# A change to a kernel

A Trainium2 kernel in raw Bass. Each change is traced through the code before it is run; then its result is given, and at the end why.

## The inputs

From the reference program:

~~~python
kernel_name = 'mk_xattn_ffn_d1_seqx_r4_625a29'
~~~

The reference program's inputs, by name, type and shape:

~~~text
x: float32 [4, 1024, 256]
ctx_1024: float32 [4, 154, 256]
L0_xattn_Wq: float32 [256, 256]
L0_xattn_Wk: float32 [256, 256]
L0_xattn_Wv: float32 [256, 256]
L0_xattn_Wp: float32 [256, 256]
L0_xattn_bp: float32 [256]
L0_xattn_ln_g: float32 [16]
L0_xattn_ln_b: float32 [16]
L0_ffn_W_r: float32 [256, 256]
L0_ffn_W_k: float32 [256, 256]
L0_ffn_W_v: float32 [256, 256]
L0_ffn_mu_r: float32 [256]
L0_ffn_mu_k: float32 [256]
~~~

## The kernel

This version passes the check below. Parts that the changes do not touch are left out, as marked.

~~~python
from contextlib import ExitStack
import numpy as np
import concourse.bass as bass
from concourse import mybir
ALU = mybir.AluOpType
ACT = mybir.ActivationFunctionType
F32 = mybir.dt.float32
F32R = mybir.dt.float32r
I32 = mybir.dt.int32
AX_X = mybir.AxisListType.X
P = 128
B, N, C = 4, 1024, 256
M, H, D = 154, 16, 16
SCALE = 8.0 / D
EPS = 1e-5
T = 512
BLOCKS = B * N // T
J = T // P
KC = C // P
G = H // 2
GROUPS = H // 4
M0, M1 = P, M - P
SLOT = 32
KPAD = M + 6
ROW_HI, ROW_HI2, ROW_LO, ROW_ONE, ROW_MAX, ROWS = 0, 32, 64, 96, 98, 102
WQ, WK, WV, WP, FR, FK, FV = range(7)
NW = 7
AUX_MU_R, AUX_MU_K, AUX_G, AUX_B, AUX_BP, AUX_ID = 0, 2, 4, 20, 36, 36 + C
AUX = AUX_ID + P
def wait(eng, sem, value):
    if isinstance(value, int) and value <= 0:
        return
    eng.wait_ge(sem, value)
class Steps:
    def __init__(self, eng, sem, before):
        self.eng, self.sem, self.before, self.n = eng, sem, before, 0
    def then(self, ins):
        self.n += 1
        ins.then_inc(self.sem, 1)
        self.eng.wait_ge(self.sem, self.before + self.n)
def xattn_ffn(nc, x, context, weights, aux, out):
    x_rows = x.rearrange("(t j p) c -> t p j c", j=J, p=P)
    out_rows = out.rearrange("(t j p) c -> t p j c", j=J, p=P)
    with ExitStack() as stack:
        def sb(name, shape, dt=F32):
            return stack.enter_context(nc.sbuf_tensor(name, shape, dt))
        def ps(name, shape):
            return stack.enter_context(nc.psum_tensor(name, shape, F32))
        def sem(name):
            return stack.enter_context(nc.semaphore(name))
# ... lines 51 to 72 left out
        x_in = sb("x_in", [P, 2, J, C])
# ... lines 74 to 92 left out
        on = sb("on", [P, J, C])
# ... lines 94 to 104 left out
        ps_w = ps("ps_w", [P, 2, T])
        def sems(text):
            return [sem(name) for name in text.split()]
        aux_in, wq_in, wkv_in, w_rest_in, cx_in, x_landed, zeroed, centred, w_steps = sems(
            "aux_in wq_in wkv_in w_rest_in cx_in x_landed zeroed centred w_steps")
        kp_ready, kf_copied, v_copied, k0_steps, pk_steps, k_products, k_scaled, k_steps, ks_ready = sems(
            "kp_ready kf_copied v_copied k0_steps pk_steps k_products k_scaled k_steps ks_ready")
        kt_ready, kt_copied, keys_odd = sems("kt_ready kt_copied keys_odd")
        mv1_ready, rs1_ready, xn1_ready, x1t_ready, x1t_copied = sems("mv1_ready rs1_ready xn1_ready x1t_ready x1t_copied")
        q_ready, q_squared, q_steps, qn_ready = sems("q_ready q_squared q_steps qn_ready")
# ... lines 115 to 123 left out
        ln1_steps, ln2_steps, p1_steps, p2_steps, xk_begun, xr_begun, xk_ready, xr_ready = sems(
            "ln1_steps ln2_steps p1_steps p2_steps xk_begun xr_begun xk_ready xr_ready")
        k2_ready, relu_ready, kact_ready = sems("k2_ready relu_ready kact_ready")
        r_ready, tanh_ready, gate_ready, kv2_ready, gated, out_ready, stored, last_ready, last_stored = sems(
            "r_ready tanh_ready gate_ready kv2_ready gated out_ready stored last_ready last_stored")
        ZEROED = 14
        Q_STEPS = 12
        KP_STEPS = 3
        QH, KH = J * H, 2 * H
        UNITS = 2 * J
        EXPS = 5 * GROUPS
        block = stack.enter_context(nc.Block())
        def rounds(eng, one_round):
            one_round(0, 0, 0, False, True)
            with eng.Fori(0, (BLOCKS - 2) // 2) as i:
                one_round(2 * i + 1, i + 1, 1, True, True)
                one_round(2 * i + 2, i + 1, 0, True, True)
            one_round(BLOCKS - 1, B, 1, True, False)
        @block.sync
        def _(sp):
            def load_x(t, par):
                sp.dma_start(x_in[:, par], x_rows[t]).then_inc(x_landed, 16)
            def load_context(b):
                if not (isinstance(b, int) and b == 0):
                    wait(sp, kp_ready, 2 * b)
                sp.dma_start(cx[:, :, 0:M], context[b]).then_inc(cx_in, 16)
            def copy_keys(b):
                wait(sp, o_ready, GROUPS * 2 * b)
                sp.dma_start(kb[0:ROWS, 1].bitcast(F32), kb[0:ROWS, 0].bitcast(F32)).then_inc(keys_odd, 16)
                sp.dma_start(kr[0:ROWS, 1].bitcast(F32), kr[0:ROWS, 0].bitcast(F32)).then_inc(keys_odd, 16)
                sp.dma_start(vm[:, 1], vm[:, 0]).then_inc(keys_odd, 16)
# ... lines 155 to 163 left out
            def place_maxima(t, par, gr):
                wait(sp, ct_copied, GROUPS * t + gr + 1)
                for g in range(2):
                    sp.dma_start(xq[ROW_MAX:ROWS, par, 2 * gr + g, :].bitcast(F32),
                                 ct[4 * g:4 * g + 4, :]).then_inc(max_placed[g], 16)
            def one_round(t, b, par, finish, prepare):
                if prepare:
                    load_x(t + 1, 1 - par)
                    if par == 1:
                        load_context(b)
                if par == 0:
                    copy_keys(b)
                place_maxima(t, par, 1)
                place_maxima(t, par, 2)
                if prepare:
                    stack_queries(t + 1, 1 - par)
                place_maxima(t, par, 3)
                if prepare:
                    place_maxima(t + 1, 1 - par, 0)
            load_x(0, 0)
            sp.dma_start(aux_sb[:, :], aux).then_inc(aux_in, 16)
            sp.wait_ge(zeroed, 1)
            load_context(0)
            stack_queries(0, 0)
# ... lines 188 to 195 left out
        def _(pe):
            reader = [[], []]
            def free(hf):
                for sem_, count in reader[hf]:
                    wait(pe, sem_, count)
            def transpose_tiles(src, hf, done):
                for j in range(J):
                    last = pe.transpose(ps_w[:, hf, P * j:P * j + P], src[:, j, P * hf:P * hf + P], ident)
                last.then_inc(done, 1)
# ... lines 205 to 218 left out
            def x1_transposed(t):
                pe.wait_ge(xn1_ready, t + 1)
                for hf in range(2):
                    free(hf)
                    transpose_tiles(xn, hf, x1t_ready)
                    reader[hf] = [(x1t_copied, 2 * t + hf + 1)]
            def queries(t, hf):
                pe.wait_ge(x1t_copied, 2 * (t + 1))
                free(hf)
                project_rows(x1t, WQ, hf, q_ready)
                reader[hf] = [(q_squared, 2 * t + hf + 1)]
            def q_transposed(t):
                for hf in range(2):
                    free(hf)
                    pe.wait_ge(qn_ready, 2 * (t + 1))
                    transpose_tiles(qn, hf, qt_ready)
                    reader[hf] = [(ql_ready, 2 * t + hf + 1)]
            def keys(b):
                pe.wait_ge(cx_in, 16 * (b + 1))
                for ch in range(2):
                    free(ch)
                    for kc in range(KC):
                        last = pe.matmul(ps_w[:, ch, :], cx[:, kc, P * ch:P * ch + P],
                                         w[:, kc, WK:WV + 1, :].rearrange("p a b -> p (a b)"),
                                         start=(kc == 0), stop=(kc == KC - 1))
                    last.then_inc(kp_ready, 1)
                    reader[ch] = [(v_copied, b + 1)]
# ... lines 246 to 278 left out
            def maxima_transposed(m):
                pe.wait_ge(cs_ready, m + 1)
                for j in range(J):
                    last = pe.transpose(ps_b[0:8, 0, P * j:P * j + P], cs[:, j].rearrange("p g q -> p (g q)"), ident)
                last.then_inc(ct_ready, 1)
# ... lines 284 to 298 left out
            def weigh_values(t, par, gr):
                pe.wait_ge(e_ready, EXPS * t + 5 * gr + 5)
                wait(pe, on_ready, GROUPS * t + gr)
                pe.matmul(ps_o[:, :], vr[:, par, gr, :], e[:, (5 * gr + 4) % 10, :], start=True, stop=False,
                          skip_group_check=True)
                for k in range(4):
                    last = pe.matmul(ps_o[SLOT * k:SLOT * k + SLOT, :], vm[:, par, 4 * gr + k, :],
                                     e[:, (5 * gr + k) % 10, :], start=False, stop=True,
                                     skip_group_check=True)
                last.then_inc(o_ready, 1)
            def values_transposed(t, gr):
                pe.wait_ge(o_copied, GROUPS * t + gr + 1)
                for j in range(J):
                    last = pe.transpose(ps_o[:, P * j:P * j + P], osb[:, P * j:P * j + P], ident)
                last.then_inc(on_t_ready, 1)
            def o_transposed(t):
                pe.wait_ge(on_ready, GROUPS * (t + 1))
                for hf in range(2):
                    pe.wait_ge(gated, 2 * t + hf + 1)
                    transpose_tiles(on, hf, ot_ready)
                    reader[hf] = [(ot_split, 2 * t + hf + 1)]
            def out_projection(t, hf):
                free(hf)
                pe.wait_ge(ot_split, 2 * (t + 1))
                project_parts(ot, qh, wp_high, wp_low, hf, y_ready)
                reader[hf] = [(x2_ready, 2 * t + hf + 1)]
            def x2_transposed(t):
                for hf in range(2):
                    free(hf)
                    pe.wait_ge(xn2_ready, t + 1)
                    transpose_tiles(xn, hf, x2t_ready)
                    reader[hf] = [(x2t_copied, 2 * t + hf + 1)]
            def ffn_keys(t, hf):
                free(hf)
                pe.wait_ge(xk_ready, 2 * (t + 1))
                for kc in range(KC):
                    last = pe.matmul(ps_w[:, hf, :], w[:, kc, FK, P * hf:P * hf + P], xk[:, kc, :],
                                     start=(kc == 0), stop=(kc == KC - 1))
                last.then_inc(k2_ready, 1)
                reader[hf] = [(relu_ready, 2 * t + hf + 1)]
            def ffn_gate(t, hf):
                free(hf)
                pe.wait_ge(xr_ready, 2 * (t + 1))
                project_rows(xr, FR, hf, r_ready)
                reader[hf] = [(tanh_ready, 2 * t + hf + 1)]
            def ffn_values(t, hf):
                free(hf)
                pe.wait_ge(kact_ready, 2 * (t + 1))
                project_rows(xd, FV, hf, kv2_ready)
                reader[hf] = [(gated, 2 * t + hf + 3)]
            def one_round(t, b, par, finish, prepare):
                score_units(t, b, par, 1, 0, 1)
                if finish:
                    o_transposed(t - 1)
                attend(t, par, 0, 3)
                score_units(t, b, par, 1, 2, 3)
                attend(t, par, 4, 4)
                score_units(t, b, par, 1, 4, 5)
                if prepare and par == 1:
                    keys(b)
                elif finish:
                    out_projection(t - 1, 0)
                weigh_values(t, par, 0)
                score_units(t, b, par, 1, 6, 7)
                if prepare and par == 1:
                    out_projection(t - 1, 0)
                if finish:
                    out_projection(t - 1, 1)
                maxima_transposed(GROUPS * t + 1)
                if prepare:
                    x1_transposed(t + 1)
                values_transposed(t, 0)
                score_units(t, b, par, 2, 0, 1)
                if prepare:
                    queries(t + 1, 0)
                attend(t, par, 5, 7)
                if prepare:
                    queries(t + 1, 1)
                score_units(t, b, par, 2, 2, 3)
                attend(t, par, 8, 9)
                score_units(t, b, par, 2, 4, 7)
                weigh_values(t, par, 1)
                maxima_transposed(GROUPS * t + 2)
                if finish:
                    x2_transposed(t - 1)
                values_transposed(t, 1)
                score_units(t, b, par, 3, 0, 1)
                if prepare:
                    q_transposed(t + 1)
                attend(t, par, 10, 13)
                if finish:
                    ffn_keys(t - 1, 0)
                score_units(t, b, par, 3, 2, 3)
                if finish:
                    ffn_keys(t - 1, 1)
                score_units(t, b, par, 3, 4, 5)
                attend(t, par, 14, 14)
                score_units(t, b, par, 3, 6, 7)
                weigh_values(t, par, 2)
                maxima_transposed(GROUPS * t + 3)
                if prepare and par == 1:
                    keys_transposed(b, 0, 3)
                elif finish:
                    ffn_gate(t - 1, 0)
                values_transposed(t, 2)
                if prepare and par == 1:
                    keys_transposed(b, 4, 5)
                    ffn_gate(t - 1, 0)
                if finish:
                    ffn_gate(t - 1, 1)
                if prepare:
                    score_units(t + 1, b, 1 - par, 0, 0, 1)
                attend(t, par, 15, 18)
                if prepare:
                    score_units(t + 1, b, 1 - par, 0, 2, 3)
                attend(t, par, 19, 19)
                if prepare:
                    score_units(t + 1, b, 1 - par, 0, 4, 5)
                if finish:
                    ffn_values(t - 1, 0)
                if prepare:
                    score_units(t + 1, b, 1 - par, 0, 6, 7)
                weigh_values(t, par, 3)
                if prepare:
                    maxima_transposed(GROUPS * (t + 1))
                values_transposed(t, 3)
                if finish:
                    ffn_values(t - 1, 1)
            pe.wait_ge(aux_in, 16)
            x1_transposed(0)
            pe.wait_ge(centred, 1)
            keys(0)
            pe.wait_ge(centred, 2)
            for hf in range(2):
                queries(0, hf)
# ... lines 434 to 437 left out
            pe.wait_ge(wp_split, 1)
            rounds(pe, one_round)
            last = BLOCKS - 1
            o_transposed(last)
            for hf in range(2):
                free(hf)
                out_projection(last, hf)
# ... lines 445 to 452 left out
        def _(act):
# ... lines 454 to 459 left out
            def norm1(t, par):
                normalize_rows(0, t, x_in[:, par], rs1_ready, xn1_ready)
            def norm2(t):
                normalize_rows(1, t, x2, rs2_ready, xn2_ready)
            def x1_copy(t):
                for hf in range(2):
                    act.wait_ge(x1t_ready, 2 * t + hf + 1)
                    nc.scalar.activation(x1t[:, hf, :], ps_w[:, hf, :], ACT.Copy).then_inc(x1t_copied, 1)
            def q_copy(t, hf):
                act.wait_ge(q_ready, 2 * t + hf + 1)
                nc.scalar.activation(qn[:, 2 * hf:2 * hf + 2, :].rearrange("p j c -> p (j c)"),
                                     ps_w[:, hf, :], ACT.Copy)
                nc.scalar.activation(ql[:, hf, :], ps_w[:, hf, :], ACT.Square).then_inc(q_squared, 1)
            def q_high(t):
                for hf in range(2):
                    act.wait_ge(qt_ready, 2 * t + hf + 1)
                    nc.scalar.activation(qh[:, hf, :], ps_w[:, hf, :],
                                         ACT.Copy).then_inc(qh_ready, 1)
# ... lines 478 to 503 left out
            def maxima_copy(m):
                for placed in max_placed:
                    wait(act, placed, 16 * m)
                act.wait_ge(ct_ready, m + 1)
                nc.scalar.activation(ct[:, :], ps_b[0:8, 0, :], ACT.Copy).then_inc(ct_copied, 1)
            def exponentials(t, first, last):
                for n in range(first, last + 1):
                    if n % 5 == 0:
                        wait(act, o_ready, GROUPS * t + n // 5 - 1)
                    act.wait_ge(a_ready, EXPS * t + n + 1)
                    nc.scalar.activation(e[:, n % 10, :], ps_a[:, n % 3, :], ACT.Exp).then_inc(e_ready, 1)
            def o_copy(t, gr):
                act.wait_ge(o_ready, GROUPS * t + gr + 1)
                nc.scalar.activation(osb[:, :], ps_o[:, :], ACT.Copy).then_inc(o_copied, 1)
            def on_copy(t):
                for hf in range(2):
                    act.wait_ge(ot_ready, 2 * t + hf + 1)
                    nc.scalar.activation(ot[:, hf, :], ps_w[:, hf, :], ACT.Copy).then_inc(ot_copied, 1)
# ... lines 522 to 528 left out
            def scale_before(t, par, mixed, begun):
                first = KC if mixed is xr else 0
                act.wait_ge(x2t_copied, 2 * (t + 1))
                for hf in range(2):
                    nc.scalar.activation(mixed[:, hf, :], x2t[:, par, hf, 0:T], ACT.Copy,
                                         scale=rest[:, first + hf:first + hf + 1]).then_inc(begun, 1)
            def ffn_relu(t):
                for hf in range(2):
                    act.wait_ge(k2_ready, 2 * t + hf + 1)
                    nc.scalar.activation(xd[:, hf, :], ps_w[:, hf, :], ACT.Relu).then_inc(relu_ready, 1)
            def ffn_square(t):
                for hf in range(2):
                    act.wait_ge(relu_ready, 2 * t + hf + 1)
                    nc.scalar.activation(xd[:, hf, :], xd[:, hf, :], ACT.Square).then_inc(kact_ready, 1)
            def ffn_tanh(t, hf):
                if hf == 0:
                    wait(act, stored, 16 * (t + 1))
                act.wait_ge(r_ready, 2 * t + hf + 1)
                nc.scalar.activation(rt[:, 2 * hf:2 * hf + 2, :].rearrange("p j c -> p (j c)"),
                                     ps_w[:, hf, :], ACT.Tanh, scale=0.5).then_inc(tanh_ready, 1)
            def ffn_gate(t):
                act.wait_ge(tanh_ready, 2 * (t + 1))
                gate = rt[:, :, :].rearrange("p j c -> p (j c)")
                nc.scalar.activation(gate, gate, ACT.Copy, scale=0.5, bias=0.5).then_inc(gate_ready, 1)
            def one_round(t, b, par, finish, prepare):
                if finish:
                    on_copy(t - 1)
                exponentials(t, 0, 4)
                if prepare and par == 1:
                    keys_copy(b)
                if prepare:
                    norm1(t + 1, 1 - par)
                o_copy(t, 0)
                maxima_copy(GROUPS * t + 1)
                if prepare:
                    x1_copy(t + 1)
                if prepare:
                    q_copy(t + 1, 0)
                exponentials(t, 5, 7)
                if prepare:
                    q_copy(t + 1, 1)
                exponentials(t, 8, 9)
                if finish:
                    norm2(t - 1)
                o_copy(t, 1)
                maxima_copy(GROUPS * t + 2)
                if finish:
                    x2_copy(t - 1, 1 - par)
                    scale_before(t - 1, 1 - par, xk, xk_begun)
                if prepare:
                    q_high(t + 1)
                exponentials(t, 10, 12)
                if finish:
                    scale_before(t - 1, 1 - par, xr, xr_begun)
                exponentials(t, 13, 13)
                if finish:
                    ffn_relu(t - 1)
                exponentials(t, 14, 14)
                if finish:
                    ffn_square(t - 1)
                o_copy(t, 2)
                maxima_copy(GROUPS * t + 3)
                if prepare and par == 1:
                    keys_stacked(b, 0, 5)
                if finish:
                    for hf in range(2):
                        ffn_tanh(t - 1, hf)
                exponentials(t, 15, 17)
                exponentials(t, 18, 19)
                if finish:
                    ffn_gate(t - 1)
                o_copy(t, 3)
                if prepare:
                    maxima_copy(GROUPS * (t + 1))
            act.dma_start(w[:, :, WK:WV + 1, :], weights[:, :, WK:WV + 1, :]).then_inc(wkv_in, 16)
            act.dma_start(w[:, :, WQ, :], weights[:, :, WQ, :]).then_inc(wq_in, 16)
            act.dma_start(w[:, :, WV + 1:NW, :], weights[:, :, WV + 1:NW, :]).then_inc(w_rest_in, 16)
            norm1(0, 0)
            x1_copy(0)
# ... lines 608 to 610 left out
            q_high(0)
            act.wait_ge(w_rest_in, 16)
            nc.scalar.activation(wp_high[:, :, :], w[:, :, WP, :], ACT.Copy).then_inc(w_high, 1)
            keys_stacked(0, 0, 5)
            maxima_copy(0)
            rounds(act, one_round)
            last = BLOCKS - 1
            on_copy(last)
# ... lines 619 to 628 left out
        def _(dve):
            K_STEPS = 2
# ... lines 631 to 634 left out
            def guess(steps, heads_):
                v, h, y, squares = (qst[:, s, heads_] for s in (0, 1, 2, 4))
                steps.then(dve.tensor_scalar(v, squares, 1.0 / D, EPS, ALU.mult, ALU.add))
                dve.tensor_scalar(h, v, -0.5, None, ALU.mult)
                steps.then(dve.tensor_scalar(y.bitcast(I32), v.bitcast(I32), -0.5, float(0x5F3759DF),
                                             ALU.mult, ALU.add))
            def newton(steps, heads_, times):
                h, y, a = (qst[:, s, heads_] for s in (1, 2, 3))
                for _ in range(times):
                    steps.then(dve.tensor_tensor(a, y, y, ALU.mult))
                    steps.then(dve.tensor_tensor(a, a, h, ALU.mult))
                    steps.then(dve.scalar_tensor_tensor(y, a, 1.5, y, ALU.add, ALU.mult))
# ... lines 647 to 652 left out
                for j in range(J):
                    last = dve.bn_aggr(mv[:, which, j, :], st[:, which, j, :])
                last.then_inc(done, 1)
            def norm1_statistics(t, par):
                dve.wait_ge(x_landed, 16 * (t + 1))
                row_statistics(0, t, x_in[:, par], mv1_ready)
            def norm2_statistics(t):
                dve.wait_ge(x2_ready, 2 * (t + 1))
                row_statistics(1, t, x2, mv2_ready)
            def square_sums_q(t, hf):
                dve.wait_ge(q_squared, 2 * t + hf + 1)
                return dve.tensor_reduce(qst[:, 4, 2 * H * hf:2 * H * hf + 2 * H], heads(ql[:, hf, :]), AX_X, ALU.add)
            def square_sums_k(b):
                dve.wait_ge(kf_copied, b + 1)
                return dve.tensor_reduce(qst[:, 4, QH:QH + KH], kt[:, :, :].rearrange("p a (h d) -> p (a h) d", d=D),
                                         AX_X, ALU.add)
            def queries(t):
                for hf in range(2):
                    half = heads(qn[:, 2 * hf:2 * hf + 2, :].rearrange("p j c -> p (j c)"))
                    dve.tensor_tensor(half, half, spread(qst[:, 2, 2 * H * hf:2 * H * hf + 2 * H], 2 * H),
                                      ALU.mult).then_inc(qn_ready, 1)
            def q_low(t):
                for hf in range(2):
                    dve.wait_ge(qh_ready, 2 * t + hf + 1)
                    dve.tensor_tensor(ql[:, hf, :].bitcast(F32R), ps_w[:, hf, :], qh[:, hf, :].bitcast(F32),
                                      ALU.subtract).then_inc(ql_ready, 1)
            def place_values(b):
                wait(dve, o_ready, GROUPS * (2 * b - 1))
                wait(dve, keys_odd, 64 * b)
                dve.wait_ge(kf_copied, b + 1)
                dve.tensor_copy(vm[:, 0, :, 0:D], heads(ps_w[:, 0, C:2 * C]))
                for k in range(4):
                    last = dve.tensor_copy(
                        vr[SLOT * k:SLOT * k + M1, 0, :, SLOT * k:SLOT * k + D],
                        ps_w[0:M1, 1, C:2 * C].rearrange("p (a k d) -> p a k d", k=4, d=D)[:, :, k, :])
                last.then_inc(v_copied, 1)
# ... lines 689 to 710 left out
            def maxima(m, first, last):
                for u in range(first, last + 1):
                    dve.wait_ge(b_ready, UNITS * m + u + 1)
                    dve.tensor_reduce(nmax[:, u // 2, 2 * (u % 2):2 * (u % 2) + 2],
                                      ps_b[:, u % 2, 0:2 * M].rearrange("p (a m) -> p a m", a=2),
                                      AX_X, ALU.max, negate=True).then_inc(b_read, 1)
            def split_maxima(m):
                dve.wait_ge(b_read, UNITS * (m + 1))
                by_head = nmax[:, :, :].rearrange("p j q -> p (j q)")
                high, low = (cs[:, :, :, :].rearrange("p j g (a s) -> p (j g a) s", s=2)[:, :, s] for s in range(2))
                dve.tensor_copy(high.bitcast(F32R), by_head).then_inc(c_steps, 1)
                dve.wait_ge(c_steps, m + 1)
                dve.tensor_tensor(low.bitcast(F32R), by_head, high, ALU.subtract).then_inc(cs_ready, 1)
            def divide(t, gr):
                dve.wait_ge(on_t_ready, GROUPS * t + gr + 1)
                by_slot = ps_o[:, :].rearrange("p (j k d) -> p j k d", k=4, d=SLOT)
                dve.reciprocal(rl[:, :, :], by_slot[:, :, :, D]).then_inc(o_steps, 1)
                dve.wait_ge(o_steps, GROUPS * t + gr + 1)
                dve.tensor_tensor(on[:, :, 4 * D * gr:4 * D * gr + 4 * D].rearrange("p j (k d) -> p j k d", d=D),
                                  by_slot[:, :, :, 0:D], rl[:, :, :].unsqueeze(3).broadcast_to([P, J, 4, D]),
                                  ALU.mult).then_inc(on_ready, 1)
# ... lines 732 to 736 left out
            def residual(t, par, hf):
                if hf == 0:
                    dve.wait_ge(out_ready, 2 * t + 1)
                dve.wait_ge(y_ready, 2 * t + hf + 1)
                dve.tensor_tensor(x2[:, 2 * hf:2 * hf + 2, :].rearrange("p j c -> p (j c)"), ps_w[:, hf, :],
                                  xb[:, par, 2 * hf:2 * hf + 2, :].rearrange("p j c -> p (j c)"),
                                  ALU.add).then_inc(x2_ready, 1)
            def mix(t, par, mixed, begun, done, mu):
                for hf in range(2):
                    dve.wait_ge(begun, 2 * t + hf + 1)
                    dve.scalar_tensor_tensor(mixed[:, hf, :], x2t[:, par, hf, 1:T + 1],
                                             aux_sb[:, mu + hf:mu + hf + 1], mixed[:, hf, :],
                                             ALU.mult, ALU.add).then_inc(done, 1)
            def half_of(ap, hf):
                return ap[:, 2 * hf:2 * hf + 2, :].rearrange("p j c -> p (j c)")
            def gate_values(t, hf):
                dve.wait_ge(gate_ready, t + 1)
                dve.wait_ge(kv2_ready, 2 * t + hf + 1)
                dve.tensor_tensor(half_of(rt, hf), half_of(rt, hf), ps_w[:, hf, :], ALU.mult).then_inc(gated, 1)
            def one_round(t, b, par, finish, prepare):
                new_keys = prepare and par == 1
                m = GROUPS * t + 1
                maxima(m, 0, 1)
                if finish:
                    ot_low(t - 1)
                maxima(m, 2, 5)
                if prepare:
                    norm1_statistics(t + 1, 1 - par)
                if new_keys:
                    place_values(b)
                if finish and not new_keys:
                    residual(t - 1, 1 - par, 0)
                maxima(m, 6, 7)
                split_maxima(m)
                if new_keys:
                    residual(t - 1, 1 - par, 0)
                if finish:
                    residual(t - 1, 1 - par, 1)
                divide(t, 0)
                if finish:
                    norm2_statistics(t - 1)
                maxima(m + 1, 0, 1)
                if prepare:
                    steps = Steps(dve, q_steps, Q_STEPS * (t + 1))
                    if new_keys:
                        square_sums_k(b)
                    square_sums_q(t + 1, 0)
                    maxima(m + 1, 2, 3)
                    steps.then(square_sums_q(t + 1, 1))
                    heads_ = slice(0, QH + KH if new_keys else QH)
                    maxima(m + 1, 4, 5)
                    guess(steps, heads_)
                    maxima(m + 1, 6, 7)
                else:
                    maxima(m + 1, 2, 7)
                split_maxima(m + 1)
                if prepare:
                    newton(steps, heads_, 3)
                    queries(t + 1)
                divide(t, 1)
                if finish:
                    mix(t - 1, 1 - par, xk, xk_begun, xk_ready, AUX_MU_K)
                if prepare:
                    q_low(t + 1)
                maxima(m + 2, 0, 1)
                if finish:
                    mix(t - 1, 1 - par, xr, xr_begun, xr_ready, AUX_MU_R)
                maxima(m + 2, 2, 5)
                if new_keys:
                    stack_keys(b)
                maxima(m + 2, 6, 7)
                split_maxima(m + 2)
                divide(t, 2)
                if prepare:
                    maxima(m + 3, 0, 7)
                    split_maxima(m + 3)
                if finish:
                    gate_values(t - 1, 0)
                divide(t, 3)
                if finish:
                    gate_values(t - 1, 1)
            dve.memset(spare[:, :], 0.0).then_inc(gated, 2)
            norm1_statistics(0, 0)
            for n, (weight, landed) in enumerate(((WK, wkv_in), (WQ, wq_in))):
                dve.wait_ge(landed, 16)
                for kc in range(KC):
                    last = dve.tensor_reduce(wsum[:, n, kc, :], heads(w[:, kc, weight, :]), AX_X, ALU.add)
                last.then_inc(w_steps, 1)
                dve.wait_ge(w_steps, 1 + n)
                for kc in range(KC):
                    last = dve.scalar_tensor_tensor(heads(w[:, kc, weight, :]), spread(wsum[:, n, kc, :], H), -1.0 / D,
# ... lines 828 to 857 left out
            queries(0)
            stack_keys(0)
            q_low(0)
            maxima(0, 0, UNITS - 1)
            split_maxima(0)
            rounds(dve, one_round)
            last = BLOCKS - 1
# ... lines 865 to 875 left out
        def _(pool):
            def rstd(which, t, ready, done, steps_sem):
                pool.wait_ge(ready, t + 1)
                steps = Steps(pool, steps_sem, 2 * t)
                pool.tensor_tensor(nm[:, which, :], mv[:, which, :, 0], minus_one[:, :], ALU.mult)
                steps.then(pool.tensor_tensor(ve[:, which, :], mv[:, which, :, 1], eps[:, :], ALU.add))
                steps.then(pool.tensor_tensor(rs[:, which, :], ve[:, which, :], minus_half[:, :], ALU.pow))
                pool.tensor_tensor(nb[:, which, :], nm[:, which, :], rs[:, which, :], ALU.mult).then_inc(done, 1)
            def with_bias(t, par):
                wait(pool, x2_ready, 2 * (t - 1))
                pool.wait_ge(x_landed, 16 * (t + 1))
                pool.tensor_tensor(xb[:, par], x_in[:, par],
                                   aux_sb[:, AUX_BP:AUX_BP + C].unsqueeze(1).broadcast_to([P, J, C]),
                                   ALU.add).then_inc(xb_ready, 1)
# ... lines 890 to 902 left out
            def output(t):
                for hf in range(2):
                    pool.wait_ge(gated, 2 * t + hf + 3)
                    half = slice(2 * hf, 2 * hf + 2)
                    pool.tensor_tensor(rt[:, half], rt[:, half], x2[:, half], ALU.add).then_inc(out_ready, 1)
                pool.wait_ge(out_ready, 2 * (t + 1) + 1)
                pool.dma_start(out_rows[t], rt[:, :, :]).then_inc(stored, 16)
            def one_round(t, b, par, finish, prepare):
                if prepare:
                    rstd(0, t + 1, mv1_ready, rs1_ready, p1_steps)
                if finish:
                    rstd(1, t - 1, mv2_ready, rs2_ready, p2_steps)
                if prepare and par == 1:
                    scale_keys(b, q_steps, Q_STEPS * (t + 2))
                if prepare:
                    with_bias(t + 1, 1 - par)
                if finish:
                    output(t - 1)
            steps = Steps(pool, zeroed, 0)
            steps.then(pool.memset(cx[:, :, M:2 * P], 0.0))
# ... lines 923 to 937 left out
            pool.dma_start(spare2[:, :], aux[:, 0:2]).then_inc(stored, 16)
            pool.wait_ge(w_steps, 3)
            scale_keys(0, k0_steps, Q_STEPS)
            with_bias(0, 0)
            pool.wait_ge(w_high, 1)
            pool.tensor_tensor(wp_low[:, :, :], w[:, :, WP, :], wp_high[:, :, :].bitcast(F32),
                               ALU.subtract).then_inc(wp_split, 1)
            rounds(pool, one_round)
            rstd(1, BLOCKS - 1, mv2_ready, rs2_ready, p2_steps)
def kernel(x, ctx_1024, L0_xattn_Wq, L0_xattn_Wk, L0_xattn_Wv, L0_xattn_Wp, L0_xattn_bp, L0_xattn_ln_g,
           L0_xattn_ln_b, L0_ffn_W_r, L0_ffn_W_k, L0_ffn_W_v, L0_ffn_mu_r, L0_ffn_mu_k):
# ... lines 949 to 954 left out
    stacked = np.stack([np.asarray(m).T for m in (L0_xattn_Wq, L0_xattn_Wk, L0_xattn_Wv, L0_xattn_Wp,
                                                  L0_ffn_W_r, L0_ffn_W_k, L0_ffn_W_v)])
    arrays = {
        "x": np.ascontiguousarray(np.asarray(x).reshape(B * N, C)),
        "context": np.ascontiguousarray(np.asarray(ctx_1024).reshape(B, M, KC, P).transpose(0, 3, 2, 1)),
        "weights": np.ascontiguousarray(stacked.reshape(NW, KC, P, C).transpose(2, 1, 0, 3)),
        "aux": np.ascontiguousarray(np.concatenate(
# ... lines 962 to 965 left out
    args = [nc.dram_tensor(name, a.shape, mybir.dt.from_np(a.dtype), kind="ExternalInput").ap()
            for name, a in arrays.items()]
    out = nc.dram_tensor("out", (B * N, C), F32, kind="ExternalOutput").ap()
# ... lines 969 to 972 left out
~~~

## The check

Each version is built for the chip and then run in the instruction-level simulator with its race detector on. The run must end, and the outputs must be finite and agree with the reference within bounds. A version can fail by a data race, a semaphore race, a deadlock, NaN or inf, wrong values, a read of memory that it has not written, or a refusal by the build. The simulator fills memory that was never written with NaN and refuses most reads of bytes that still belong to an earlier tile. The race detector takes semaphore waits and drains, with what follows from them, as order. Queue order serves between TensorE's matmuls and transposes, except in the row-tile case below; on another engine it does not order a compute instruction's write after an earlier compute instruction's read, whatever the distance. It also counts as data races, when nothing orders them, two engines on one PSUM bank and 32-partition quadrant, reads included; two matmuls from different row tiles of one tiling mode into one bank and quadrant; and two Pool instructions in which different Q7 cores both read or both write the same 16 partitions, the cores being counted from each operand's start partition. A wait on an engine's compute instruction covers its earlier compute instructions. Most reads of SBUF or PSUM bytes last written under another tensor's name are refused, padding included.

## Change 1, to the kernel above

~~~diff
--- before.py
+++ after.py
@@ -107,8 +107,8 @@
             return [sem(name) for name in text.split()]
         aux_in, wq_in, wkv_in, w_rest_in, cx_in, x_landed, zeroed, centred, w_steps = sems(
             "aux_in wq_in wkv_in w_rest_in cx_in x_landed zeroed centred w_steps")
-        kp_ready, kf_copied, v_copied, k0_steps, pk_steps, k_products, k_scaled, k_steps, ks_ready = sems(
-            "kp_ready kf_copied v_copied k0_steps pk_steps k_products k_scaled k_steps ks_ready")
+        kp_ready, kf_copied, v_copied, k0_steps, k_summed, pk_steps, k_products, k_scaled, k_steps, ks_ready = sems(
+            "kp_ready kf_copied v_copied k0_steps k_summed pk_steps k_products k_scaled k_steps ks_ready")
         kt_ready, kt_copied, keys_odd = sems("kt_ready kt_copied keys_odd")
         mv1_ready, rs1_ready, xn1_ready, x1t_ready, x1t_copied = sems("mv1_ready rs1_ready xn1_ready x1t_ready x1t_copied")
         q_ready, q_squared, q_steps, qn_ready = sems("q_ready q_squared q_steps qn_ready")
@@ -168,7 +168,7 @@
                                  ct[4 * g:4 * g + 4, :]).then_inc(max_placed[g], 16)
             def one_round(t, b, par, finish, prepare):
                 if prepare:
-                    load_x(t + 1, 1 - par)
+                    load_x(t + 2, par)
                     if par == 1:
                         load_context(b)
                 if par == 0:
@@ -180,7 +180,8 @@
                 place_maxima(t, par, 3)
                 if prepare:
                     place_maxima(t + 1, 1 - par, 0)
-            load_x(0, 0)
+            for t in range(2):
+                load_x(t, t)
             sp.dma_start(aux_sb[:, :], aux).then_inc(aux_in, 16)
             sp.wait_ge(zeroed, 1)
             load_context(0)
@@ -314,7 +315,7 @@
             def o_transposed(t):
                 pe.wait_ge(on_ready, GROUPS * (t + 1))
                 for hf in range(2):
-                    pe.wait_ge(gated, 2 * t + hf + 1)
+                    free(hf)
                     transpose_tiles(on, hf, ot_ready)
                     reader[hf] = [(ot_split, 2 * t + hf + 1)]
             def out_projection(t, hf):
@@ -347,80 +348,80 @@
                 project_rows(xd, FV, hf, kv2_ready)
                 reader[hf] = [(gated, 2 * t + hf + 3)]
             def one_round(t, b, par, finish, prepare):
+                new_keys = prepare and par == 1
+                if finish:
+                    reader[0], reader[1] = [(gated, 2 * t - 1)], [(gated, 2 * t)]
                 score_units(t, b, par, 1, 0, 1)
+                if prepare:
+                    x1_transposed(t + 1)
+                attend(t, par, 0, 3)
                 if finish:
                     o_transposed(t - 1)
-                attend(t, par, 0, 3)
                 score_units(t, b, par, 1, 2, 3)
+                if prepare:
+                    queries(t + 1, 0)
                 attend(t, par, 4, 4)
                 score_units(t, b, par, 1, 4, 5)
-                if prepare and par == 1:
-                    keys(b)
-                elif finish:
-                    out_projection(t - 1, 0)
+                if prepare:
+                    queries(t + 1, 1)
                 weigh_values(t, par, 0)
                 score_units(t, b, par, 1, 6, 7)
-                if prepare and par == 1:
+                if new_keys:
+                    keys(b)
+                maxima_transposed(GROUPS * t + 1)
+                if finish:
                     out_projection(t - 1, 0)
-                if finish:
-                    out_projection(t - 1, 1)
-                maxima_transposed(GROUPS * t + 1)
-                if prepare:
-                    x1_transposed(t + 1)
                 values_transposed(t, 0)
                 score_units(t, b, par, 2, 0, 1)
-                if prepare:
-                    queries(t + 1, 0)
                 attend(t, par, 5, 7)
-                if prepare:
-                    queries(t + 1, 1)
+                if finish:
+                    out_projection(t - 1, 1)
                 score_units(t, b, par, 2, 2, 3)
                 attend(t, par, 8, 9)
-                score_units(t, b, par, 2, 4, 7)
+                score_units(t, b, par, 2, 4, 5)
+                if prepare:
+                    q_transposed(t + 1)
+                score_units(t, b, par, 2, 6, 7)
                 weigh_values(t, par, 1)
                 maxima_transposed(GROUPS * t + 2)
-                if finish:
-                    x2_transposed(t - 1)
                 values_transposed(t, 1)
                 score_units(t, b, par, 3, 0, 1)
-                if prepare:
-                    q_transposed(t + 1)
+                if finish:
+                    x2_transposed(t - 1)
                 attend(t, par, 10, 13)
-                if finish:
-                    ffn_keys(t - 1, 0)
-                score_units(t, b, par, 3, 2, 3)
-                if finish:
-                    ffn_keys(t - 1, 1)
-                score_units(t, b, par, 3, 4, 5)
+                score_units(t, b, par, 3, 2, 5)
                 attend(t, par, 14, 14)
                 score_units(t, b, par, 3, 6, 7)
                 weigh_values(t, par, 2)
                 maxima_transposed(GROUPS * t + 3)
-                if prepare and par == 1:
-                    keys_transposed(b, 0, 3)
-                elif finish:
-                    ffn_gate(t - 1, 0)
+                if finish:
+                    ffn_keys(t - 1, 0)
                 values_transposed(t, 2)
-                if prepare and par == 1:
-                    keys_transposed(b, 4, 5)
-                    ffn_gate(t - 1, 0)
-                if finish:
-                    ffn_gate(t - 1, 1)
-                if prepare:
+                if finish:
+                    ffn_keys(t - 1, 1)
+                if new_keys:
+                    keys_transposed(b, 0, 5)
+                if prepare and not new_keys:
                     score_units(t + 1, b, 1 - par, 0, 0, 1)
                 attend(t, par, 15, 18)
+                if finish:
+                    ffn_gate(t - 1, 0)
+                if new_keys:
+                    score_units(t + 1, b, 1 - par, 0, 0, 1)
                 if prepare:
                     score_units(t + 1, b, 1 - par, 0, 2, 3)
                 attend(t, par, 19, 19)
                 if prepare:
                     score_units(t + 1, b, 1 - par, 0, 4, 5)
                 if finish:
-                    ffn_values(t - 1, 0)
+                    ffn_gate(t - 1, 1)
                 if prepare:
                     score_units(t + 1, b, 1 - par, 0, 6, 7)
                 weigh_values(t, par, 3)
                 if prepare:
                     maxima_transposed(GROUPS * (t + 1))
+                if finish:
+                    ffn_values(t - 1, 0)
                 values_transposed(t, 3)
                 if finish:
                     ffn_values(t - 1, 1)
@@ -438,6 +439,7 @@
             pe.wait_ge(wp_split, 1)
             rounds(pe, one_round)
             last = BLOCKS - 1
+            reader[0], reader[1] = [(gated, 2 * last + 1)], [(gated, 2 * last + 2)]
             o_transposed(last)
             for hf in range(2):
                 free(hf)
@@ -551,51 +553,49 @@
                 gate = rt[:, :, :].rearrange("p j c -> p (j c)")
                 nc.scalar.activation(gate, gate, ACT.Copy, scale=0.5, bias=0.5).then_inc(gate_ready, 1)
             def one_round(t, b, par, finish, prepare):
+                new_keys = prepare and par == 1
+                if prepare:
+                    x1_copy(t + 1)
+                exponentials(t, 0, 3)
                 if finish:
                     on_copy(t - 1)
-                exponentials(t, 0, 4)
-                if prepare and par == 1:
+                if prepare:
+                    q_copy(t + 1, 0)
+                exponentials(t, 4, 4)
+                if prepare:
+                    q_copy(t + 1, 1)
+                o_copy(t, 0)
+                if new_keys:
                     keys_copy(b)
-                if prepare:
-                    norm1(t + 1, 1 - par)
-                o_copy(t, 0)
                 maxima_copy(GROUPS * t + 1)
-                if prepare:
-                    x1_copy(t + 1)
-                if prepare:
-                    q_copy(t + 1, 0)
-                exponentials(t, 5, 7)
-                if prepare:
-                    q_copy(t + 1, 1)
-                exponentials(t, 8, 9)
-                if finish:
-                    norm2(t - 1)
+                exponentials(t, 5, 9)
+                if prepare:
+                    q_high(t + 1)
                 o_copy(t, 1)
                 maxima_copy(GROUPS * t + 2)
                 if finish:
+                    norm2(t - 1)
                     x2_copy(t - 1, 1 - par)
                     scale_before(t - 1, 1 - par, xk, xk_begun)
-                if prepare:
-                    q_high(t + 1)
                 exponentials(t, 10, 12)
                 if finish:
                     scale_before(t - 1, 1 - par, xr, xr_begun)
-                exponentials(t, 13, 13)
-                if finish:
-                    ffn_relu(t - 1)
-                exponentials(t, 14, 14)
-                if finish:
-                    ffn_square(t - 1)
+                exponentials(t, 13, 14)
                 o_copy(t, 2)
                 maxima_copy(GROUPS * t + 3)
-                if prepare and par == 1:
+                if finish:
+                    ffn_relu(t - 1)
+                    ffn_square(t - 1)
+                if new_keys:
                     keys_stacked(b, 0, 5)
-                if finish:
-                    for hf in range(2):
-                        ffn_tanh(t - 1, hf)
-                exponentials(t, 15, 17)
-                exponentials(t, 18, 19)
-                if finish:
+                exponentials(t, 15, 18)
+                if finish:
+                    ffn_tanh(t - 1, 0)
+                exponentials(t, 19, 19)
+                if prepare:
+                    norm1(t + 2, par)
+                if finish:
+                    ffn_tanh(t - 1, 1)
                     ffn_gate(t - 1)
                 o_copy(t, 3)
                 if prepare:
@@ -612,6 +612,7 @@
             act.wait_ge(w_rest_in, 16)
             nc.scalar.activation(wp_high[:, :, :], w[:, :, WP, :], ACT.Copy).then_inc(w_high, 1)
             keys_stacked(0, 0, 5)
+            norm1(1, 1)
             maxima_copy(0)
             rounds(act, one_round)
             last = BLOCKS - 1
@@ -759,56 +760,60 @@
                 maxima(m, 0, 1)
                 if finish:
                     ot_low(t - 1)
-                maxima(m, 2, 5)
-                if prepare:
-                    norm1_statistics(t + 1, 1 - par)
-                if new_keys:
-                    place_values(b)
-                if finish and not new_keys:
-                    residual(t - 1, 1 - par, 0)
+                maxima(m, 2, 3)
+                if prepare:
+                    steps = Steps(dve, q_steps, Q_STEPS * (t + 1))
+                    square_sums_q(t + 1, 0)
+                maxima(m, 4, 5)
+                if prepare:
+                    steps.then(square_sums_q(t + 1, 1))
                 maxima(m, 6, 7)
                 split_maxima(m)
                 if new_keys:
+                    place_values(b)
+                    square_sums_k(b).then_inc(k_summed, 1)
+                    dve.wait_ge(k_summed, b)
+                if prepare:
+                    heads_ = slice(0, QH + KH if new_keys else QH)
+                    guess(steps, heads_)
+                    newton(steps, heads_, 2)
+                maxima(m + 1, 0, 1)
+                if prepare:
+                    newton(steps, heads_, 1)
+                    queries(t + 1)
+                if finish:
                     residual(t - 1, 1 - par, 0)
+                divide(t, 0)
+                maxima(m + 1, 2, 3)
                 if finish:
                     residual(t - 1, 1 - par, 1)
-                divide(t, 0)
+                maxima(m + 1, 4, 5)
                 if finish:
                     norm2_statistics(t - 1)
-                maxima(m + 1, 0, 1)
-                if prepare:
-                    steps = Steps(dve, q_steps, Q_STEPS * (t + 1))
-                    if new_keys:
-                        square_sums_k(b)
-                    square_sums_q(t + 1, 0)
-                    maxima(m + 1, 2, 3)
-                    steps.then(square_sums_q(t + 1, 1))
-                    heads_ = slice(0, QH + KH if new_keys else QH)
-                    maxima(m + 1, 4, 5)
-                    guess(steps, heads_)
-                    maxima(m + 1, 6, 7)
-                else:
-                    maxima(m + 1, 2, 7)
+                maxima(m + 1, 6, 7)
                 split_maxima(m + 1)
                 if prepare:
-                    newton(steps, heads_, 3)
-                    queries(t + 1)
+                    q_low(t + 1)
                 divide(t, 1)
+                maxima(m + 2, 0, 1)
                 if finish:
                     mix(t - 1, 1 - par, xk, xk_begun, xk_ready, AUX_MU_K)
-                if prepare:
-                    q_low(t + 1)
-                maxima(m + 2, 0, 1)
+                maxima(m + 2, 2, 5)
                 if finish:
                     mix(t - 1, 1 - par, xr, xr_begun, xr_ready, AUX_MU_R)
-                maxima(m + 2, 2, 5)
+                maxima(m + 2, 6, 7)
+                split_maxima(m + 2)
                 if new_keys:
                     stack_keys(b)
-                maxima(m + 2, 6, 7)
-                split_maxima(m + 2)
                 divide(t, 2)
-                if prepare:
-                    maxima(m + 3, 0, 7)
+                if prepare and not new_keys:
+                    norm1_statistics(t + 2, par)
+                if prepare:
+                    maxima(m + 3, 0, 3)
+                if new_keys:
+                    norm1_statistics(t + 2, par)
+                if prepare:
+                    maxima(m + 3, 4, 7)
                     split_maxima(m + 3)
                 if finish:
                     gate_values(t - 1, 0)
@@ -858,6 +863,7 @@
             queries(0)
             stack_keys(0)
             q_low(0)
+            norm1_statistics(1, 1)
             maxima(0, 0, UNITS - 1)
             split_maxima(0)
             rounds(dve, one_round)
@@ -908,14 +914,13 @@
                 pool.wait_ge(out_ready, 2 * (t + 1) + 1)
                 pool.dma_start(out_rows[t], rt[:, :, :]).then_inc(stored, 16)
             def one_round(t, b, par, finish, prepare):
-                if prepare:
-                    rstd(0, t + 1, mv1_ready, rs1_ready, p1_steps)
                 if finish:
                     rstd(1, t - 1, mv2_ready, rs2_ready, p2_steps)
                 if prepare and par == 1:
                     scale_keys(b, q_steps, Q_STEPS * (t + 2))
                 if prepare:
                     with_bias(t + 1, 1 - par)
+                    rstd(0, t + 2, mv1_ready, rs1_ready, p1_steps)
                 if finish:
                     output(t - 1)
             steps = Steps(pool, zeroed, 0)
@@ -942,6 +947,7 @@
             pool.wait_ge(w_high, 1)
             pool.tensor_tensor(wp_low[:, :, :], w[:, :, WP, :], wp_high[:, :, :].bitcast(F32),
                                ALU.subtract).then_inc(wp_split, 1)
+            rstd(0, 1, mv1_ready, rs1_ready, p1_steps)
             rounds(pool, one_round)
             rstd(1, BLOCKS - 1, mv2_ready, rs2_ready, p2_steps)
 def kernel(x, ctx_1024, L0_xattn_Wq, L0_xattn_Wk, L0_xattn_Wv, L0_xattn_Wp, L0_xattn_bp, L0_xattn_ln_g,
@@ -955,7 +961,7 @@
     stacked = np.stack([np.asarray(m).T for m in (L0_xattn_Wq, L0_xattn_Wk, L0_xattn_Wv, L0_xattn_Wp,
                                                   L0_ffn_W_r, L0_ffn_W_k, L0_ffn_W_v)])
     arrays = {
-        "x": np.ascontiguousarray(np.asarray(x).reshape(B * N, C)),
+        "x": np.concatenate([np.asarray(x).reshape(B * N, C), np.zeros((T, C), np.float32)]),
         "context": np.ascontiguousarray(np.asarray(ctx_1024).reshape(B, M, KC, P).transpose(0, 3, 2, 1)),
         "weights": np.ascontiguousarray(stacked.reshape(NW, KC, P, C).transpose(2, 1, 0, 3)),
         "aux": np.ascontiguousarray(np.concatenate(
~~~

### Trace

1. Hunks in diff order:
 - Names: a new semaphore `k_summed`.
 - SP round: `load_x(t + 2, par)` replaces `load_x(t + 1, 1 - par)`; touches `x_in[:, par]` and `x_landed`.
 - SP prologue: `for t in range(2): load_x(t, t)`; `x_in[:, 0]`, `x_in[:, 1]`, `x_landed`.
 - PE `o_transposed`: `free(hf)` in place of a wait on `gated`; `ps_w` banks.
 - PE round: new order of `x1_transposed`, `queries`, `keys`, projections and FFN; `reader` reset at the round's start and before the epilogue.
 - ACT round: reordered to match; `norm1(t + 2, par)`; prologue `norm1(1, 1)`; `xn`.
 - DVE round: reordered; `newton` split 2 + 1; `k_summed` increment and wait; statistics for t+2; prologue `norm1_statistics(1, 1)`.
 - Pool: `rstd(0, t + 2, ...)` after `with_bias(t + 1, ...)`; prologue `rstd(0, 1, ...)`.
 - Host: `x` gains 512 rows of zeros.

2. `k_summed`. In rounds with `new_keys`, t = 1, 3, 5 and b = 1, 2, 3. Each does one `square_sums_k(b).then_inc(k_summed, 1)` and `dve.wait_ge(k_summed, b)`. Values 1, 2, 3 match. Round 7 has `prepare` False, so it adds none. The wait orders the key sums before `guess`. Closed.

3. Does the early reload overwrite `x_in[:, par]` while block t is being read? The readers are `norm1_statistics(t)`, `with_bias(t)` and `norm1(t)`. SP reaches round t after `place_maxima(t, par, 0)` of round t-1, which waits `ct_copied >= 4t + 1`. On ACT `maxima_copy(GROUPS * t)` comes after `norm1(t + 1, ...)`, which is given `rs1_ready`; the body of `normalize_rows` is partly left out. On Pool `rstd(0, t + 1)` now follows `with_bias(t)` in round t-1, so that increment covers the read. For t=0 the prologue has `with_bias(0, 0)`, `rstd(0, 1)`, then ACT's `norm1(1, 1)` before `maxima_copy(0)`. SP's own prologue tail is left out, but round 0 never places group 0 of block 0, so it belongs there. The reload is closed by the `rs1_ready` chain.

4. Bounds. BLOCKS is 8; `prepare` holds for t = 0..6, so the last load is block 8, rows 4096..4607. `np.zeros((T, C), np.float32)` supplies them. The variance there is 0, `eps` is added before the power, and the result is finite. `norm1(8)` writes `xn` in round 6, and `norm2(6)` overwrites it in round 7. Between them `maxima_copy` in round 7 waits `max_placed`, which follows SP's wait on the `ct_copied` raised after `norm1(8)`. Ordered.

5. `x_landed` in steady state. At the start of round t, load t+1 has been observed: `norm1_statistics(t + 1)` waited for `16 * (t + 2)`, and step 3's chain carries that to SP. Load t+2 then takes the count to 16(t+3), alone in flight. Good for t = 1 (count 32 to 48) and t = 6 (112 to 144 is wrong arithmetic for one load).

6. Correction to step 5: at t = 6 loads 0..7 give 128, and load 8 takes the count to 144. One load in flight; the conclusion holds.

7. `x_landed` in the prologue. SP issues `sp.dma_start(x_in[:, par], x_rows[t]).then_inc(x_landed, 16)` for t=0 and again for t=1 with no wait between. DVE runs `norm1_statistics(0, 0)`, whose `dve.wait_ge(x_landed, 16 * (t + 1))` asks for 16. Pool's `with_bias(0, 0)` also asks for 16. The total that can arrive is 32. Does the value 16 mean that load 0 landed?

8. The Trainium skill, on DMA, says that each of the engines taking part posts its own +1 on finishing, and that two DMAs in flight sharing one semaphore can satisfy a wait meant for the first with early completions of the second. Both loads span 128 partitions, so each uses 16 engines. Eight increments from load 0 and eight from load 1 make 16 with half of block 0 missing. Sharing SP's queue does not settle it: the same page says completion is not FIFO per issuing engine.

9. Is there another order? Before the change `load_x(0, 0)` stood alone; `load_x(1, 1)` came in round 0, behind the `ct_copied` chain that starts from statistics of block 0. That chain is what kept the two apart, and the prologue loop issues load 1 ahead of it. `aux_in`, `zeroed` and `cx_in` gate other things and come after both loads. Nothing printed orders load 1's increments after DVE's wait for 16. The wait can be met by different increments, on the first instructions of the run.

10. PE banks. At round t the override gives `gated` 2t-1 and 2t; `gate_values(t - 2, hf)` brings the count to 2t-1+hf, since `gated` starts with 2. For t=1 these are 1 and 2, met by the memset alone, while `ps_w` was last read by `q_low(1)`. PE's `maxima_transposed` waits `cs_ready` from `split_maxima(m + 2)`, later than `q_low` on DVE, so round 1's writes follow. The epilogue values 15 and 16 match `gate_values(6)`.

11. Deadlock, briefly. With new keys, PE does `score_units(..., 1, 6, 7)`, `keys(b)`, then `maxima_transposed`; DVE does `split_maxima(m)` then `place_values(b)`; ACT does `o_copy(t, 0)` then `keys_copy(b)`. No cycle. At the end of a round, `norm1(t + 2)` needs Pool, which needs statistics placed before units 4 to 7 of the next maxima; PE supplies units 0 to 3 before needing `ffn_tanh` half 1. No cycle in the printed lines. `keys_transposed`, `keys_stacked`, `score_units` and `stack_keys` are partly left out.

12. `q_steps`: one step from the sums, two from `guess`, six plus three from `newton`, twelve in all, matching `Q_STEPS = 12`. `qn` is written by `q_copy` and covered by `q_squared`. `mv` for t+2 is written after DVE waited `q_squared` for block t+1, which comes after `norm1(t + 1)` on ACT and hence after Pool's `rstd(0, t + 1)` read. Closed.

13. Weighing. The reordering, the padding and the resets close. The prologue's two unserialised loads on `x_landed`, with waits at 16, do not. The fault is a semaphore condition first; the unordered read of `x_in[:, 0]` is its consequence. The forecast is a semaphore race at the first wait on `x_landed`.

Verdict before the run: it fails with a semaphore race (chance of passing: 10 in 100).

### Result

The version failed with a semaphore race.

~~~text
SemaphoreRace: DVE (I-2589) waits for semaphore $105 x_landed >= 16, which can be met by SP (I-52) (incremented it to 16) and also by SP (I-53) (incremented it to 32): on hardware the wait may pass after either.
~~~

## Trying a fix

Steps 7 to 9 of the trace found this: I-52 is `load_x(0, 0)`, I-53 is `load_x(1, 1)`, and DVE's wait for 16 is in `norm1_statistics(0, 0)`. The repair makes SP wait for 16 before issuing the second load; this also protects Pool's wait in `with_bias(0, 0)`.

~~~diff
--- before.py
+++ after.py
@@ -181,7 +181,8 @@
                 if prepare:
                     place_maxima(t + 1, 1 - par, 0)
-            for t in range(2):
-                load_x(t, t)
+            load_x(0, 0)
             sp.dma_start(aux_sb[:, :], aux).then_inc(aux_in, 16)
+            sp.wait_ge(x_landed, 16)
+            load_x(1, 1)
             sp.wait_ge(zeroed, 1)
             load_context(0)
~~~

Load 1's increments now follow the sixteen of load 0, so waits for 16 have one meaning. Load 0 depends on no other engine, so the new SP wait adds no cycle. Later loads follow statistics of the preceding block through the maxima chain, likely including group 0 in the left-out prologue. The main remaining risk is a fault in the large reordering that the first message hid; the printed counts and bank orders speak against one. Chance of passing: 87 in 100.

The patched version passed the check.

The pass confirms that SP's wait for 16 between the two prologue loads removes the race for DVE's and Pool's waits alike (not run on a chip). It cures the fault. It gives up the overlap of these two loads and holds back `load_context(0)`, issued behind them on SP. The forecast guessed, as it said, at group 0 in SP's left-out prologue. The reordering passed as a whole; no hunk was tested alone.

## Why change 1 failed

The deciding rule is in the Trainium skill's DMA page: up to 16 engines each post +1 as they finish, so with two loads in flight a wait for the first one's count can be met by early increments of the second. Before the change `load_x(0, 0)` stood alone, and `load_x(1, 1)` came in round 0, likely behind the `ct_copied` chain (part of SP's prologue is left out). On a chip. A chip could be harmed: the skill page reports stale partitions read in this situation on trn2; this kernel was not run there.

The trace in hindsight. The forecast was right, and by the real cause: steps 7 to 9 hold. Step 5 is false: "t = 1 (count 32 to 48)". At round 1 loads 0 to 2 have already given 48, and load 3 takes it to 64; 32 to 48 belongs to round 0. Step 5's "112 to 144" is also false; step 6 gives the right 128 to 144. Neither changes the conclusion of one load in flight per round. Steps 3, 9 and 11 leaned on partly omitted bodies or prologue lines. The patched version, with the same reordering, `reader` resets and padding, settles the doubts of steps 3, 4, 10 and 11 as far as the check goes.

To carry over. When a change prefetches one more DMA ahead, list every wait on its semaphore and check that each increment which a wait does not count is ordered after that wait, or after the increments that it counts. The patch does the second: load 1 is issued only when load 0's sixteen have arrived, whether or not DVE and Pool have passed their waits. A semaphore for each load in flight also keeps the counts apart. The prologue needs its own count.
